# A change to a kernel

A Trainium2 kernel in raw Bass. Each change is traced through the code before it is run; then its result is given, and at the end why.

## The inputs

The reference program's inputs, by name, type and shape:

~~~text
L0_attn_x: float32 [4, 1024, 128]
L0_attn_conv_w: float32 [3, 128]
L0_attn_W_bc: float32 [128, 32]
L0_attn_b_bc: float32 [32]
L0_attn_W_dt: float32 [128, 8]
L0_attn_b_dt: float32 [8]
L0_attn_W_dtp: float32 [8, 128]
L0_attn_b_dtp: float32 [128]
L0_attn_A_log: float32 [128, 16]
L0_attn_Dcoeff: float32 [128]
L0_ffn_w_gate: float32 [352, 128]
L0_ffn_w_up: float32 [352, 128]
L0_ffn_w_down: float32 [128, 352]
~~~

## The kernel

This version passes the check below. Parts that the changes do not touch are left out, as marked.

~~~python
import concourse.bass as bass
from concourse import mybir
from contextlib import ExitStack
fp32 = mybir.dt.float32
bf16 = mybir.dt.bfloat16
u16 = mybir.dt.uint16
ALU = mybir.AluOpType
ACT = mybir.ActivationFunctionType
AX = mybir.AxisListType
BATCH, LENGTH, D = 4, 1024, 128
N = 16
RANK = 8
INNER = 352
UNIT = 512
UNITS = BATCH * LENGTH // UNIT
TILES = UNIT // 128
# ... lines 17 to 21 left out
BLOCK = 16
# ... lines 23 to 43 left out
AT = {
# ... lines 45 to 48 left out
    "act variance": 10, "act y": 11, "act x square": 7, "act h square": 7, "dve db": (15, 3, 7, 11), "pool dtx": 1,
    "dve tiles": (GROUPS, GROUPS, GROUPS + 1, GROUPS + 1),
    "dve x quant": {0: (4, False), 1: (5, True), 2: (5, False), 5: (9, False)},
    "dve h quant": {0: (1, False), 1: (4, False), 2: (5, True), 5: (8, False)}, "pool x norm": 3, "pool xq": 8,
    "pool h norm": 4, "pool h sum": 13, "pool h codes": 15, "pool hq": GROUPS,
# ... lines 54 to 64 left out
POOL_CODES = 2
# ... lines 66 to 73 left out
    def at(self, each, more=0):
        return self.first * each + more
# ... lines 76 to 87 left out
class Order:
# ... lines 89 to 92 left out
    def mark(self, instruction):
        self.n += 1
        return instruction.then_inc(self.semaphore, 1)
# ... lines 96 to 101 left out
def build(nc, x, conv_w, w_bc, b_bc, w_dt, b_dt, w_dtp, b_dtp, a_log, dcoeff, w_gate, w_up, w_down, out):
# ... lines 103 to 106 left out
    with ctx:
# ... lines 108 to 136 left out
        WCOLS = 2 * 3 * D + INNER
# ... lines 138 to 157 left out
        xq = sb("xq", [128, TILES, D])
# ... lines 159 to 164 left out
        class Quant:
            def __init__(self, blocks, rows):
                self.amax, self.scale, self.inv = blocks
                self.norm, self.magic, self.square = rows
# ... lines 169 to 176 left out
        qh = quant_buffers("qh", TILES * INNER)
# ... lines 178 to 198 left out
        ps_b = pb("ps_b", [128, UNIT])
        ps_y = pb("ps_y", [128, UNIT])
        ps_prep = pb("ps_prep", [128, UNIT])
        ps_f1 = pb("ps_f1", [128, 512])
        ps_f2 = pb("ps_f2", [128, 512])
        def tail_quant(i, norm):
            return Quant([tail_amax[:, i, :, 0:TAIL_PAIR], tail_blocks[:, i, 0, :], tail_blocks[:, i, 1, :]],
                         [norm, tail_magic[:, i, 0:INNER // 2].bitcast(bf16), tail_square[:, i, :, 0:TAIL_LINE]])
        def lines(t):
            return t.rearrange("p (a k) -> p a k", k=TAIL_LINE)
        near_gate = (ps_f1, ps_b, ps_decay[2], ps_f1)
        near_up = (ps_f2, ps_decay[0], ps_decay[1], ps_f2)
        last_r, last_r_twin, last_x_norm, last_scale = ps_decay[0], ps_y, ps_b, ps_y[:, 0:TILES * D // BLOCK]
        last_gate = (ps_f1, ps_b, ps_y, ps_decay[0])
        last_up = (ps_f2, ps_decay[2], ps_f2, ps_decay[2])
        last_turn = (ps_decay[1], ps_decay[2], ps_decay[2], ps_decay[1])
        last_order = (0, 1, 3, 2)
        last_down = (ps_f1, ps_f2, ps_y, ps_decay[0])
# ... lines 217 to 228 left out
        def gate_bank(f, i):
            return near_gate[i] if f.first == UNITS - 2 else (ps_f1, ps_f2)[i % 2]
        def up_bank(f, i):
            return near_up[i] if f.first == UNITS - 2 else (ps_f1, ps_f2)[i % 2]
# ... lines 233 to 275 left out
        end_y = sem("end_y")
        rstd_done = [sem(f"rstd_done{n}") for n in range(2)]
# ... lines 278 to 318 left out
        h_sum_done = sem("h_sum_done")
# ... lines 320 to 399 left out
        def _(act):
# ... lines 401 to 418 left out
            def head(a):
                act.wait_ge(prep_mm, 1)
                nc.scalar.activation(x_feat[0][:, 1:UNIT + 1], ps_prep[:], ACT.Copy).then_inc(prep_evac, PREP_EVAC)
# ... lines 422 to 427 left out
                for n in range(STATES):
                    rows = slice(n * E, (n + 1) * E)
# ... lines 430 to 434 left out
                nc.scalar.activation(dtx[:, 0, :], ps_prep[:], ACT.Softplus, bias=bz[:]).then_inc(dt_out, 1)
# ... lines 436 to 451 left out
            def setup_weights(slot):
                if slot == 7:
# ... lines 454 to 456 left out
                    nc.scalar.activation(up_t[:], ps_f2[:, 0:INNER], ACT.Copy, scale=CODE_SCALE).then_inc(wt_taken, 1)
# ... lines 458 to 462 left out
            def x_of(a, o):
# ... lines 464 to 466 left out
                nc.scalar.activation(x_feat[o][:, 1:UNIT + 1], ps_prep[:], ACT.Copy).then_inc(prep_evac, 1)
            def u_of(a, o):
# ... lines 469 to 471 left out
                nc.scalar.activation(u_feat[o][:], ps_prep[:], ACT.Silu).then_inc(u_done, 1)
            def dt_of(a):
# ... lines 474 to 477 left out
                nc.scalar.activation(dtx[:, 0, :], ps_prep[:], ACT.Softplus, bias=bz[:]).then_inc(dt_out, 1)
            def c_of(a, o, m):
# ... lines 480 to 482 left out
                nc.scalar.activation(c_rep[o][:, m, :], ps_prep[:], ACT.Identity,
# ... lines 484 to 503 left out
            def variance(u, n, tile, out=None):
                if u.beyond(1):
                    act.wait_ge(rstd_done[n], u.at(1))
# ... lines 507 to 510 left out
            def rstd_of(u, n):
# ... lines 512 to 515 left out
                nc.scalar.activation(rstd[:], log_var[:], ACT.Exp, scale=-0.5).then_inc(rstd_done[n], 1)
# ... lines 517 to 529 left out
            def x1_of(f):
                act.wait_ge(rstd_done[0], f.at(1, 1))
# ... lines 532 to 537 left out
            def square_x(f, norm):
# ... lines 539 to 541 left out
                nc.scalar.activation(x_square[:, 0:TILES * D // BLOCK, 0:BLOCK], blocked(norm[:]), ACT.Square,
                                     scale=SQUARE_SCALE).then_inc(x_square_done, 1)
            def square_h(g):
                act.wait_ge(h_norm_done, g.at(1, 1))
                nc.scalar.activation(qh.magic[:], qh.norm[:], ACT.Square, scale=SQUARE_SCALE).then_inc(h_square_done, 1)
# ... lines 547 to 559 left out
            def normalised(h, o, tile, n=1, uses=0):
                act.wait_ge(rstd_done[n], h.at(1, 1 + uses))
# ... lines 562 to 567 left out
            def step(b, a, s, f, g, h, p):
                first = not s.beyond(1)
                for k in range(GROUPS):
# ... lines 571 to 587 left out
                    if f is not None and k == AT["act x square"]:
                        square_x(f, qx.norm)
                    if g is not None and k == AT["act h square"]:
                        square_h(g)
                    if h is not None:
                        down(h, 1 - p, k, ps_f2, True)
# ... lines 594 to 603 left out
            def tail(f, g, h, p):
# ... lines 605 to 611 left out
                def square(i):
                    if i in in_bank:
                        act.wait_ge(end_norm, in_bank.index(i) + 1)
                    else:
                        act.wait_ge(last_norm, i)
                    nc.scalar.activation(last_q[i].square, lines(last_q[i].norm), ACT.Square,
                                         scale=SQUARE_SCALE).then_inc(last_square[i], 1)
                def evacuate(i):
                    act.wait_ge(last_turned, last_order.index(i) + 1)
                    nc.scalar.activation(tail_hq_t[:, i, :], last_turn[i][:, 0:3 * 128], ACT.Copy).then_inc(last_evac, 1)
                def y_of_last(i):
                    return last_down[i][:, 0:D]
                def variance_of_last(i):
                    act.wait_ge(last_down_mm, last_order.index(i) + 1)
                    act.wait_ge(rstd_done[0], f.at(1, 1))
                    nc.scalar.activation(squares[0][:, i], y_of_last(i), ACT.Square, scale=D ** -0.5,
                                         accum_out=norm_bufs[0][0][:, i:i + 1]).then_inc(last_var, 1)
                def finish(n):
                    var, log_var, rstd = (t[:, 2 * n:2 * n + 2] for t in norm_bufs[0])
                    act.wait_ge(last_var, 2 * n + 2)
                    nc.scalar.activation(log_var, var, ACT.Ln, bias=eps[:, 0:1]).then_inc(last_ln, 1)
                    act.wait_ge(last_ln, n + 1)
                    nc.scalar.activation(rstd, log_var, ACT.Exp, scale=-0.5).then_inc(last_rstd, 1)
                    act.wait_ge(last_rstd, n + 1)
                    if n == 0:
                        act.wait_ge(stored[p], f.nth(16))
                    for j in range(2 * n, 2 * n + 2):
                        last = nc.scalar.activation(y_out[p][:, j * D:(j + 1) * D], y_of_last(j), ACT.Copy,
                                                    scale=norm_bufs[0][2][:, j:j + 1])
                    last.then_inc(last_y, 1)
                gate(g, NEAR["act tiles"] + 2)
                gate(g, NEAR["act tiles"] + 3)
                act.wait_ge(sum_done, f.at(SETS, SETS))
                nc.scalar.activation(r_feat[:], ps_y[:], ACT.Copy).then_inc(res_done, 1)
                act.wait_ge(last_r_mm, 2)
                variance(f, 0, r_of_last)
                square_x(f, last_x_norm)
                down(h, p, AT["act hq"], ps_prep)
                down(h, p, AT["act hq"] + 1, ps_decay[2])
                down(h, p, AT["act hq"] + 2, ps_prep)
                act.wait_ge(rstd_done[0], f.at(1, 1))
                act.wait_ge(down_mm, f.at(4, 4 - 4 * X1))
                for i in range(TILES):
                    last = nc.scalar.activation(x1[f.first % X1][:, i, :], r_of_last(i), ACT.Copy,
                                                scale=norm_bufs[0][2][:, i:i + 1])
                last.then_inc(x1_done, 1)
                half = TILES * INNER // 2
                act.wait_ge(h_norm_done, g.at(1, 1))
                nc.scalar.activation(qh.magic[:, 0:half], qh.norm[:, 0:half], ACT.Square,
                                     scale=SQUARE_SCALE).then_inc(h_square_done, 1)
                act.wait_ge(last_x_mm, 1)
                nc.scalar.activation(xq_t[:], last_r[:], ACT.Copy).then_inc(xq_evac, 1)
                nc.scalar.activation(qh.magic[:, half:2 * half], qh.norm[:, half:2 * half], ACT.Square,
                                     scale=SQUARE_SCALE).then_inc(h_square_done, 1)
                for i in range(TILES):
                    silu(i)
                square(0)
                tables(EXP_LN)
                square(1)
                down(g, 1 - p, AT["act hq"], ps_b)
                down(g, 1 - p, AT["act hq"] + 1, ps_y)
# ... lines 673 to 686 stand in the diff
                finish(1)
            head(Unit(0))
            run(step, tail)
        @block.gpsimd
        def _(pool):
            nc.gpsimd.memset(ident[:], 0.0).then_inc(masks, 1)
            pool.wait_ge(masks, 1)
            nc.gpsimd.affine_select(out=ident[:], in_=ident[:], compare_op=ALU.not_equal, fill=1.0, base=0,
                                    pattern=[[-1, 128]], channel_multiplier=1).then_inc(masks, 1)
            nc.gpsimd.memset(power[:], -0.5).then_inc(masks, 1)
            nc.gpsimd.memset(eps[:], EPS).then_inc(masks, 1)
            pool.wait_ge(masks, 4)
            order_x, order_h = Order(pool, x_code_order, POOL_CODES), Order(pool, h_code_order, POOL_CODES)
            def times_c(s, j, p):
                pool.wait_ge(scan_done, s.at(GROUPS, 2 * j + 2))
                if j % SET_PAIRS == 0 and not s.beyond(1):
                    pool.wait_ge(head_c_done, j // SET_PAIRS + 1)
                elif j == 0:
                    pool.wait_ge(prep_evac, s.at(PREP_EVAC, PREP_EVAC))
                if j % SET_PAIRS == 0 and (s.beyond(1) or j >= PRODUCTS):
                    pool.wait_ge(sum_done, s.at(SETS, (j - PRODUCTS) // SET_PAIRS + 1))
                nc.gpsimd.tensor_tensor(in_turn(product[:, j % PRODUCTS]), in_turn(groups(s, 2 * j, 2)),
                                        in_turn(over(c_rep[p][:, j // SET_PAIRS, :], 2)),
                                        ALU.mult).then_inc(product_done, 1)
            def dtx_of(a, o):
                pool.wait_ge(dt_out, a.at(1, 1))
                for c in range(QUADS):
                    pool.wait_ge(dt_in[c], a.at(16 * STATES))
                nc.gpsimd.tensor_tensor(dtx[:, 1, :], dtx[:, 0, :], x_feat[o][:, 1:UNIT + 1], ALU.mult).then_inc(dtx_done, 1)
            def norm_of(f):
                var, var_eps, rstd = norm_bufs[0]
                pool.wait_ge(var_done[0], f.at(1, 1))
                nc.gpsimd.tensor_tensor(var_eps[:], var[:], eps[:], ALU.add).then_inc(norm_order, 1)
                pool.wait_ge(norm_order, 1)
                nc.gpsimd.tensor_tensor(rstd[:], var_eps[:], power[:], ALU.pow).then_inc(rstd_done[0], 1)
            def code_sum(order, u, b, width, magic_done):
                order.unit(u)
                pool.wait_ge(magic_done, u.at(1, 1))
                order.mark(nc.gpsimd.tensor_tensor(b.norm[:, 0:width], b.norm[:, 0:width], b.magic[:, 0:width], ALU.add))
            def code_sub(order, b, width):
                order.need()
                order.mark(nc.gpsimd.tensor_tensor(b.magic[:, 0:width], b.norm[:, 0:width], b.magic[:, 0:width],
                                                   ALU.subtract))
            def gate(f, slot):
                if slot == AT["pool x norm"]:
                    pool.wait_ge(x_inv_done, f.at(1, 1))
                    nc.gpsimd.tensor_tensor(blocked(qx.norm[:]), blocked(flat(x1[f.first % X1][:])),
                                            spread_out(qx.inv[:, 0:TILES * D // BLOCK]), ALU.mult).then_inc(x_norm_done, 1)
                if slot == AT["pool xq"]:
                    code_sum(order_x, f, qx, TILES * D, x_magic_done)
                    code_sub(order_x, qx, TILES * D)
                    order_x.need()
                    if f.beyond(1):
                        pool.wait_ge(gate_mm, f.at(2 + TILES, 2 - 2 - TILES))
                    nc.gpsimd.tensor_tensor(blocked(flat(xq[:])), blocked(qx.magic[:, 0:TILES * D]),
                                            spread_out(qx.scale[:, 0:TILES * D // BLOCK]), ALU.mult).then_inc(xq_done, 1)
            def quant(g, slot):
                if slot == AT["pool h norm"]:
                    pool.wait_ge(h_inv_done, g.at(1, 1))
                    nc.gpsimd.tensor_tensor(blocked(qh.norm[:]), blocked(flat(hidden[:])),
                                            spread_out(qh.inv[:]), ALU.mult).then_inc(h_norm_done, 1)
                if slot == AT["pool h sum"]:
                    code_sum(order_h, g, qh, TILES * INNER, h_magic_done)
                if slot == AT["pool h codes"]:
                    code_sub(order_h, qh, TILES * INNER)
                if slot == AT["pool hq"]:
                    order_h.need()
                    if g.beyond(1):
                        pool.wait_ge(down_mm, g.at(4, -1))
                    nc.gpsimd.tensor_tensor(blocked(flat(hq[:])), blocked(qh.magic[:]),
                                            spread_out(qh.scale[:]), ALU.mult).then_inc(hq_done, 1)
            def step(b, a, s, f, g, h, p):
                for k in range(GROUPS):
                    if a is not None and k == prep_places(a)["pool dtx"]:
                        dtx_of(a, 1 - p)
                    if s is not None and k % 2 and (a is not None or k < GROUPS - QUADS):
                        times_c(s, k // 2, p)
                    if g is not None:
                        quant(g, k)
                    if a is None and k == GROUPS - 1 and AT["pool hq"] >= GROUPS:
                        quant(g, AT["pool hq"])
                    if h is not None:
                        quant(h, k + GROUPS)
                    if f is not None:
                        gate(f, k)
            def tail(f, g, h, p):
                def normalise(i):
                    pool.wait_ge(last_inv, i)
                    nc.gpsimd.tensor_tensor(blocked(last_q[i].norm), blocked(hidden[:, i, :]),
                                            spread_out(last_q[i].inv), ALU.mult).then_inc(last_norm, 1)
                def code(i):
                    q = last_q[i]
                    order_last.unit(Unit(i - 1))
                    pool.wait_ge(last_magic, i)
                    order_last.mark(nc.gpsimd.tensor_tensor(q.norm, q.norm, q.magic, ALU.add))
                    order_last.need()
                    order_last.mark(nc.gpsimd.tensor_tensor(q.magic, q.norm, q.magic, ALU.subtract))
                    order_last.need()
                    nc.gpsimd.tensor_tensor(blocked(tail_hq[:, i]), blocked(q.magic), spread_out(q.scale),
                                            ALU.mult).then_inc(last_hq, 1)
                order_last = Order(pool, last_code_order, POOL_CODES)
# ... lines 788 to 798 stand in the diff
                code(1)
                code(2)
                pool.wait_ge(end_y, 4)
                pool.wait_ge(y_done, h.at(1, 1))
                nc.gpsimd.tensor_tensor(norm_bufs[1][2][:], norm_bufs[1][0][:], power[:],
                                        ALU.pow).then_inc(rstd_done[1], 1)
            def head():
                norm, magic = qh.norm[:, 0:WCOLS], qh.magic[:, 0:WCOLS]
                pool.wait_ge(w_magic_done, 1)
                nc.gpsimd.tensor_tensor(norm, norm, magic, ALU.add).then_inc(w_code_order, 1)
                pool.wait_ge(w_code_order, 1)
                nc.gpsimd.tensor_tensor(norm, norm, magic, ALU.subtract).then_inc(w_code_order, 1)
                pool.wait_ge(w_code_order, 2)
                nc.gpsimd.tensor_tensor(blocked(wquant), blocked(norm), spread_out(qh.scale[:, 0:WCOLS // BLOCK]),
                                        ALU.mult).then_inc(wq_ready, 1)
            head()
            run(step, tail)
        @block.vector
        def _(dve):
            setup = Order(dve, setup_order, 0)
            codes = Order(dve, code_order, 0)
            codes.unit(Unit(0))
            order_g = Order(dve, gate_order, DVE_GATE)
            order_q = Order(dve, quant_order, DVE_QUANT)
            setup.unit(Unit(0))
            setup.mark(nc.vector.memset(x_feat[0][:, 0:1], 0.0))
            setup.mark(nc.vector.memset(x_feat[1][:, UNIT + 1:UNIT + 2], 0.0))
            setup.mark(nc.vector.memset(wraw[96:128, 2 * D:3 * D], 0.0))
            setup.mark(nc.vector.memset(wraw[96:128, 5 * D:6 * D], 0.0))
            setup.mark(nc.vector.memset(qx.amax[:], 1.0))
            setup.mark(nc.vector.memset(x_square[:, TILES * D // BLOCK, :], 0.0))
            dve.wait_ge(masks, 2)
            dve.wait_ge(taps_in, 16)
            nc.vector.tensor_scalar(half_taps[:], taps[:], 0.5, None, ALU.mult).then_inc(conv_order, 1)
            nc.vector.tensor_scalar(center[:], ident[:], 1.0 / D, None, ALU.subtract)
            nc.vector.tensor_reduce(out=gather[:], in_=ident[:].rearrange("p (n e) -> p e n", n=STATES),
                                    axis=AX.X, op=ALU.add)
            dve.wait_ge(conv_order, 1)
            dve.wait_ge(prep_evac, PREP_EVAC)
            nc.vector.tensor_scalar(conv_0, x_feat[0][:, 1:UNIT + 1], half_taps[:, 1:2], None,
                                    ALU.mult).then_inc(conv_order, 1)
            dve.wait_ge(conv_order, 2)
            nc.vector.scalar_tensor_tensor(out=conv_0, in0=x_feat[0][:, 0:UNIT], scalar=half_taps[:, 0:1], in1=conv_0,
                                           op0=ALU.mult, op1=ALU.add).then_inc(conv_order, 1)
            dve.wait_ge(conv_order, 3)
            dve.wait_ge(halo_in[0], 16)
            nc.vector.scalar_tensor_tensor(out=conv_0, in0=x_feat[0][:, 2:UNIT + 2], scalar=half_taps[:, 2:3], in1=conv_0,
                                           op0=ALU.mult, op1=ALU.add).then_inc(conv_done, 1)
            dve.wait_ge(z_weights, 1)
            nc.vector.tensor_copy(wz[:], ps_f1[:, 0:D]).then_inc(z_ready, 1)
            nc.vector.tensor_tensor(bz[:], ps_f1[:, D:D + 1], bdtp[:], ALU.add).then_inc(z_ready, 1)
            dve.wait_ge(conv_done, 1)
            dve.wait_ge(tanh_done, 1)
            nc.vector.scalar_tensor_tensor(out=u_feat[0][:], in0=tanh_c[:], scalar=1.0, in1=conv_0,
                                           op0=ALU.add, op1=ALU.mult).then_inc(u_done, 1)
            dve.wait_ge(vec_in, 16 * 3)
            for n in range(STATES):
                rows = slice(n * E, (n + 1) * E)
                setup.mark(nc.vector.tensor_copy(bbc_rep[rows].rearrange("p k m -> p (k m)"),
# ... lines 858 to 862 left out
            setup.mark(nc.vector.tensor_scalar(dskip1[:], dskip[:], 1.0, None, ALU.add))
# ... lines 864 to 869 left out
            def quant_op(n, src, dst, b, width, twice=1.0):
                blocks = width // BLOCK
                wide = b is qx or b is qh and width == TILES * INNER
                amax = b.amax[:].rearrange("p a r -> p (a r)") if b is qh else b.amax
                magic, norm = b.magic[:, 0:width], b.norm[:, 0:width]
                if n == 0 and wide:
                    return rows_of_amax(b, src, slice(0, blocks // ROW))
                if n == 0 and b.square is not None:
# ... lines 878 to 885 left out
                if n == 1 and b.square is not None:
# ... lines 887 to 893 left out
                if n == 3:
                    return nc.vector.tensor_tensor(blocked(norm), blocked(src), spread_out(b.inv[:, 0:blocks]),
                                                   ALU.mult)
                if n == 4:
                    high = norm.bitcast(u16).rearrange("p (w two) -> p w two", two=2)[:, :, 1]
                    return nc.vector.tensor_scalar(magic.bitcast(u16), high, EXPONENT, None, ALU.bitwise_and)
                if n == 5:
                    return nc.vector.tensor_scalar(magic, magic, 1.0, MAGIC, ALU.max, ALU.mult)
                if n == 9:
                    square, to = (x_square[:, :, 0:BLOCK], blocked(b.magic[:, 0:width + BLOCK])) if b is qx \
                        else (b.magic[:], b.magic[:]) if b.square is None else (b.square, lines(b.magic))
                    return nc.vector.tensor_scalar(to, square, MAGIC_LOW, MAGIC_HIGH, ALU.add, ALU.min)
                if n == 6:
                    return nc.vector.tensor_tensor(norm, norm, magic, ALU.add)
                if n == 7:
                    return nc.vector.tensor_tensor(norm, norm, magic, ALU.subtract)
                return nc.vector.tensor_tensor(blocked(dst), blocked(norm), spread_out(b.scale[:, 0:blocks]),
                                               ALU.mult)
            def head():
# ... lines 913 to 918 left out
                for n in range(6):
                    setup.need()
                    last = quant_op(n, wraw, wquant, qh, WCOLS)
                    if n < 5:
                        setup.mark(last)
                    else:
                        last.then_inc(w_magic_done, 1)
            def half_times_b(part):
                cs = slice(2 * part, 2 * part + 2)
# ... lines 928 to 930 left out
                nc.vector.scalar_tensor_tensor(
                    out=db[0][:, cs], in0=over(ps_b[:], 2), scalar=bbc_rep[:, 0, 0:1], in1=dt_rep[0][:, cs, 1, :],
                    op0=ALU.add, op1=ALU.mult).then_inc(db_done if part else db_half, 1)
            def times_b(s, m, p):
# ... lines 935 to 940 left out
                nc.vector.scalar_tensor_tensor(
                    out=db[m % DB][:], in0=over(ps_b[:], QUADS), scalar=bbc_rep[:, 0, m:m + 1], in1=dt_rep[p][:, :, 1, :],
# ... lines 943 to 962 left out
            def gate(f, slot, early):
                src = flat(x1[f.first % X1][:])
                for n in [n for n, place in AT["dve x quant"].items() if place == (slot, early)]:
# ... lines 966 to 982 left out
                    else:
                        order_g.mark(last)
# ... lines 985 to 989 left out
            def quant(g, slot, early):
                for n in [n for n, place in AT["dve h quant"].items() if place == (slot, early)]:
# ... lines 992 to 1000 left out
                    last = quant_op(9 if n == 5 else n, flat(hidden[:]), None, qh, TILES * INNER, HIDDEN_SCALE)
# ... lines 1002 to 1006 left out
                    else:
                        order_q.mark(last)
            def times_last_c(s, k):
# ... lines 1010 to 1013 left out
                nc.vector.scalar_tensor_tensor(
                    out=product[:, j % PRODUCTS, k % 2, :], in0=ps_prep[:], scalar=bbc_rep[:, 1, SETS - 1:SETS],
# ... lines 1016 to 1039 left out
            def tail(f, g, h, p):
                src, most = flat(hidden[:]), (TILES - 1) * INNER // BLOCK // ROW
                def first_amax_of_hidden():
                    order_q.unit(g)
                    dve.wait_ge(hidden_done, g.at(TILES, TILES - 1))
                    rows_of_amax(qh, src, slice(0, most))
                def last_amax_of_hidden():
                    gate(g, NEAR["dve tiles"][TILES - 1], False)
                    dve.wait_ge(hidden_done, g.at(TILES, TILES))
                    order_q.mark(rows_of_amax(qh, src, slice(most, TILES * INNER // BLOCK // ROW)))
                def scale_of_hidden():
                    dve.wait_ge(hq_done, g.at(1))
                    order_q.need()
                    order_q.mark(quant_op(1, None, None, qh, TILES * INNER, HIDDEN_SCALE))
                    order_q.need()
                    quant_op(2, None, None, qh, TILES * INNER, HIDDEN_SCALE).then_inc(h_inv_done, 1)
                def sum_of_hidden(cols, n):
                    dve.wait_ge(h_square_done, g.at(1, n))
                    nc.vector.tensor_scalar(qh.magic[:, cols], qh.magic[:, cols], MAGIC_LOW, MAGIC_HIGH,
                                            ALU.add, ALU.min).then_inc(h_magic_done, 1)
                    dve.wait_ge(h_magic_done, g.at(1, n))
                    nc.vector.tensor_tensor(qh.norm[:, cols], qh.norm[:, cols], qh.magic[:, cols],
                                            ALU.add).then_inc(h_sum_done, 1)
                x_inv = qx.inv[:, 0:TILES * D // BLOCK]
                def norm_of_x():
# ... lines 1065 to 1067 left out
                    order_g.mark(quant_op(0, last_r_twin[:], None, qx, TILES * D))
                    order_g.need()
                    order_g.mark(quant_op(1, None, None, qx, TILES * D))
# ... lines 1071 to 1077 left out
                    codes.mark(nc.vector.tensor_scalar(
                        last_scale.rearrange("p (a r) -> p a r", r=ROW), qx.amax[:, 0:lines_of_x, 0:ROW],
                        1.0 / (6.0 * TIE_DOWN), 1e-12, ALU.mult, ALU.max))
                def codes_of_x():
                    x_scale = x_inv
                    dve.wait_ge(x_square_done, f.at(1, 1))
                    quant_op(9, None, None, qx, TILES * D).then_inc(x_magic_done, 1)
                    dve.wait_ge(rstd_done[0], f.at(1, 1))
                    codes.need()
                    codes.mark(nc.vector.tensor_tensor(
                        x_scale.rearrange("p (q b) -> p q b", q=TILES),
                        last_scale.rearrange("p (q b) -> p q b", q=TILES),
                        norm_bufs[0][2][:].rearrange("p (q a) -> p q a", a=1).broadcast_to([128, TILES, D // BLOCK]),
                        ALU.mult))
                    dve.wait_ge(x_magic_done, f.at(1, 1))
                    codes.mark(nc.vector.tensor_tensor(last_x_norm[:], last_x_norm[:], qx.magic[:, 0:TILES * D], ALU.add))
                    codes.need()
                    codes.mark(nc.vector.tensor_tensor(last_x_norm[:], last_x_norm[:], qx.magic[:, 0:TILES * D],
                                                       ALU.subtract))
                    codes.need()
                    dve.wait_ge(gate_mm, f.at(2 + TILES, 2 - 2 - TILES))
                    nc.vector.tensor_tensor(blocked(flat(xq[:])), blocked(last_x_norm[:]), spread_out(x_scale),
                                            ALU.mult).then_inc(xq_done, 1)
                def held(i):
                    return last_q[i].norm if i in in_bank else hidden[:, i, :]
                def hidden_of_last(i):
                    dve.wait_ge(last_silu, i + 1)
                    dve.wait_ge(last_up_mm, i + 1)
                    nc.vector.tensor_tensor(held(i), hidden[:, i, :], last_up[i][:, 0:INNER],
                                            ALU.mult).then_inc(last_hidden, 1)
                    dve.wait_ge(last_hidden, i + 1)
                    codes.mark(quant_op(0, held(i), None, last_q[i], INNER, HIDDEN_SCALE))
                    codes.need()
                    codes.mark(quant_op(1, None, None, last_q[i], INNER, HIDDEN_SCALE))
                    codes.need()
                    last = quant_op(2, None, None, last_q[i], INNER, HIDDEN_SCALE)
                    if i in in_bank:
                        codes.mark(last)
                    else:
                        last.then_inc(last_inv, 1)
                def norm_of_last(i):
                    codes.need()
                    quant_op(3, held(i), None, last_q[i], INNER).then_inc(end_norm, 1)
                def magic_of_last(i):
                    dve.wait_ge(last_square[i], 1)
                    quant_op(9, None, None, last_q[i], INNER, HIDDEN_SCALE).then_inc(last_magic, 1)
                def codes_of_last(i):
                    dve.wait_ge(last_square[i], 1)
                    dve.wait_ge(end_norm, in_bank.index(i) + 1)
                    codes.mark(quant_op(9, None, None, last_q[i], INNER, HIDDEN_SCALE))
                    for n in (6, 7):
                        codes.need()
                        codes.mark(quant_op(n, None, None, last_q[i], INNER, HIDDEN_SCALE))
                    codes.need()
                    quant_op(8, None, tail_hq[:, i], last_q[i], INNER).then_inc(end_hq, 1)
                def y_of_near():
                    var, _, rstd = norm_bufs[1]
                    bank, o = ps_b[:], 1 - p
                    dve.wait_ge(down_mm, g.at(4, 4))
                    nc.vector.tensor_copy(qx.norm[:], bank).then_inc(end_y, 1)
                    dve.wait_ge(end_y, 1)
                    nc.vector.tensor_tensor(flat(xq[:]), qx.norm[:], qx.norm[:], ALU.mult).then_inc(end_y, 1)
                    dve.wait_ge(end_y, 2)
                    dve.wait_ge(rstd_done[1], g.at(1))
                    nc.vector.tensor_reduce(out=var[:], in_=xq[:], axis=AX.X, op=ALU.add).then_inc(end_y, 1)
                    dve.wait_ge(end_y, 3)
                    nc.vector.tensor_scalar(var[:], var[:], 1.0 / D, EPS, ALU.mult, ALU.add).then_inc(end_y, 1)
                    dve.wait_ge(end_y, 4)
                    dve.wait_ge(rstd_done[1], g.at(1, 1))
                    dve.wait_ge(stored[o], g.nth(16))
                    dve.wait_ge(y_done, h.at(1, 1))
                    nc.vector.tensor_tensor(
                        y_out[o][:].rearrange("p (q d) -> p q d", q=TILES), qx.norm[:].rearrange("p (q d) -> p q d", q=TILES),
                        rstd[:].rearrange("p (q a) -> p q a", a=1).broadcast_to([128, TILES, D]),
                        ALU.mult).then_inc(y_done, 1)
                times_last_c(f, GROUPS - 1)
                for i in range(TILES - 1):
                    gate(g, NEAR["dve tiles"][i], False)
                first_amax_of_hidden()
                last_amax_of_hidden()
                norm_of_x()
                scale_of_hidden()
                codes_of_x()
                for i in range(2):
                    sum_of_hidden(slice(i * TILES * INNER // 2, (i + 1) * TILES * INNER // 2), i + 1)
                hidden_of_last(0)
                norm_of_last(0)
                hidden_of_last(1)
                codes_of_last(0)
                hidden_of_last(2)
                magic_of_last(1)
                hidden_of_last(3)
                norm_of_last(3)
                magic_of_last(2)
                codes_of_last(3)
                y_of_near()
            head()
            half_times_b(0)
            run(step, tail)
        @block.tensor
        def _(pe):
            pe.wait_ge(masks, 2)
            def head(a):
                pe.wait_ge(x_in[0], 16)
                for i in range(TILES):
                    last = nc.tensor.transpose(ps_prep[:, i * 128:(i + 1) * 128], x_tok[0][:, i, :], ident[:])
                last.then_inc(prep_mm, 1)
                pe.wait_ge(z_in, 16 * 4)
                nc.tensor.matmul(ps_f1[:, 0:D], wdt_t, wdtp, start=True, stop=True)
                nc.tensor.matmul(ps_f1[:, D:D + 1], wdtp, bdt[:], start=True, stop=True).then_inc(z_weights, 1)
                pe.wait_ge(prep_evac, PREP_EVAC)
                pe.wait_ge(z_ready, 2)
                pe.wait_ge(u_done, 1)
                nc.tensor.matmul(ps_prep[:], wz[:], u_feat[0][:], start=True, stop=True).then_inc(prep_mm, PREP_MM - 1)
                pe.wait_ge(selectors, 1)
                spread_b(a, 0, 0)
                for m in range(3):
                    c_of_first(m)
            def c_of_first(m):
                if m:
                    pe.wait_ge(head_c_done, m)
                nc.tensor.matmul(ps_y[:], wbc_rep[:, 1, m], u_feat[0][:], start=True, stop=True).then_inc(head_c, 1)
            def setup_weights(slot):
                if slot == 6:
                    pe.wait_ge(wq_ready, 1)
                    pe.wait_ge(z_ready, 2)
                    for i, bank in enumerate((ps_f1, ps_f2)):
# ... lines 1205 to 1231 left out
            def prep(a, o, slot):
                at = prep_places(a)
                if slot == at["pe x"]:
# ... lines 1235 to 1238 left out
                    for i in range(TILES):
                        last = nc.tensor.transpose(ps_prep[:, i * 128:(i + 1) * 128], x_tok[o][:, i, :], ident[:])
                    last.then_inc(prep_mm, 1)
                if slot in at["pe conv"]:
# ... lines 1243 to 1247 left out
                    for tap in ((0, 1, 2)[i:] if len(at["pe conv"]) == i + 1 else (i,)):
                        last = nc.tensor.matmul(ps_prep[:], tap_diag[:, tap], x_feat[o][:, tap:tap + UNIT],
# ... lines 1250 to 1252 left out
                if slot == at["pe z"]:
                    pe.wait_ge(u_done, a.at(1, 1))
                    nc.tensor.matmul(ps_prep[:], wz[:], u_feat[o][:], start=True, stop=True).then_inc(prep_mm, 1)
            def c_of(a, o, m):
# ... lines 1257 to 1260 left out
                nc.tensor.matmul(ps_prep[:], wbc_rep[:, 1, m], u_feat[o][:], start=True, stop=True).then_inc(prep_mm, 1)
            def spread_b(u, m, o):
                if u.beyond(1) or m:
                    pe.wait_ge(db_done, u.at(SETS, m))
                nc.tensor.matmul(ps_b[:], wbc_rep[:, 0, m], u_feat[o][:], start=True, stop=True).then_inc(b_mm, 1)
            def gate(f, slot):
# ... lines 1267 to 1276 left out
                if f.first == UNITS - 2 and places(f)["pe xq"] - 4 <= slot < places(f)["pe xq"]:
                    pe.wait_ge(x1_done, f.at(1, 1))
                    unread(ps_f1, 2)
# ... lines 1280 to 1294 left out
            def gate_of(f, i):
# ... lines 1296 to 1303 left out
                nc.tensor.matmul((ps_f1, ps_f2)[i % 2][:, 0:INNER], xq_t[:, i * 128:(i + 1) * 128], gate_t[:],
                                 start=True, stop=True).then_inc(gate_mm, 1)
            def up_of(f, i):
                pe.wait_ge(*((silu_done, f.at(TILES, 3 + i)) if i < 2 else (hidden_done, f.at(TILES, i - 1))))
                nc.tensor.matmul((ps_f1, ps_f2)[i % 2][:, 0:INNER], xq_t[:, i * 128:(i + 1) * 128], up_t[:],
                                 start=True, stop=True).then_inc(up_mm, 1)
            def unread(bank, n):
                for _ in range(n):
                    nc.tensor.matmul(bank[:, 0:INNER], ident[:], gate_t[:], start=True, stop=True)
# ... lines 1313 to 1334 left out
            def down(h, slot, bank, bank_free=None, turned=0):
# ... lines 1336 to 1347 left out
                if slot in AT["pe down"]:
                    n = AT["pe down"].index(slot)
                    each = TILES // len(AT["pe down"])
                    for i in range(n * each, (n + 1) * each):
                        down_tile(h, i, bank)
            def down_tile(h, i, bank):
                if i == 0:
                    pe.wait_ge(hq_evac, h.at(3, 3))
                last = project(bank, slice(i * D, (i + 1) * D), x1[h.first % X1][:, i, :],
                               lambda j, rows: hq_t[0:rows, j, i * 128:(i + 1) * 128])
                if i == TILES - 1:
                    last.then_inc(down_mm, 1)
            def step(b, a, s, f, g, h, p):
                first = not s.beyond(1)
                for k in range(GROUPS):
# ... lines 1363 to 1383 left out
                    if h is not None:
                        down(h, k, ps_f2, (hidden_done, g.at(TILES, TILES)) if k == AT["pe hq"] else None)
# ... lines 1386 to 1395 left out
            def tail(f, g, h, p):
# ... lines 1397 to 1399 left out
                        pe.wait_ge(last_product, c + 1)
                        last = nc.tensor.matmul(ps_y[c * E:(c + 1) * E, :], gather[:],
                                                product[:, (m * SET_PAIRS + c // 2) % PRODUCTS, c % 2, :],
                                                start=False, stop=True)
                    last.then_inc(sum_done, 1)
                def r_of_last():
                    pe.wait_ge(res_done, f.at(1, 1))
                    pe.wait_ge(hidden_done, g.at(TILES, 2))
                    for bank in (last_r_twin, last_r):
                        for i in range(TILES):
                            last = nc.tensor.matmul(bank[:, i * D:(i + 1) * D], r_feat[:, i * 128:(i + 1) * 128],
                                                    center[:], start=True, stop=True)
                        last.then_inc(last_r_mm, 1)
                def x_of_last():
                    pe.wait_ge(x1_done, f.at(1, 1))
                    pe.wait_ge(xq_done, f.at(1, 1))
                    for i in range(TILES):
                        last = nc.tensor.transpose(last_r[:, i * 128:(i + 1) * 128], xq[:, i, :], ident[:])
                    last.then_inc(last_x_mm, 1)
                def gate_of_last(i):
                    gate_free = ((silu_done, f.at(TILES)), (xq_done, f.at(1, 1)), (xq_done, f.at(1, 1)),
                                 (xq_evac, f.at(1, 1)))[i]
                    if i == 0:
                        pe.wait_ge(xq_evac, f.at(1, 1))
                    pe.wait_ge(*gate_free)
                    nc.tensor.matmul(last_gate[i][:, 0:INNER], xq_t[:, i * 128:(i + 1) * 128], gate_t[:],
                                     start=True, stop=True).then_inc(last_gate_mm, 1)
                def up_of_last(i):
                    up_free = ((hidden_done, f.at(TILES)), (silu_done, f.at(TILES)), (last_hidden, 1), (last_hidden, 2))[i]
                    pe.wait_ge(*up_free)
                    nc.tensor.matmul(last_up[i][:, 0:INNER], xq_t[:, i * 128:(i + 1) * 128], up_t[:],
                                     start=True, stop=True).then_inc(last_up_mm, 1)
                def turn(i):
                    if i in in_bank:
                        pe.wait_ge(end_hq, in_bank.index(i) + 1)
                    else:
                        pe.wait_ge(last_hq, i)
                    pe.wait_ge(*{0: (hidden_done, f.at(TILES)), 1: (last_hidden, TILES),
                                 3: (last_evac, 1), 2: (last_evac, 2)}[i])
                    for j, (start, rows) in enumerate(CHUNKS):
                        last = nc.tensor.transpose(last_turn[i][0:rows, j * 128:(j + 1) * 128],
                                                   tail_hq[:, i, start:start + rows], ident[:])
                    last.then_inc(last_turned, 1)
                def project_tile(i):
                    pe.wait_ge(last_evac, last_order.index(i) + 1)
                    if i == 1:
                        pe.wait_ge(last_hidden, 3)
                    project(last_down[i], slice(0, D), x1[f.first % X1][:, i, :],
                            lambda j, rows: tail_hq_t[0:rows, i, j * 128:(j + 1) * 128]).then_inc(last_down_mm, 1)
                near_up_of(g, 2)
                sum_of_last()
                near_up_of(g, 3)
                r_of_last()
                down(h, AT["pe hq"], ps_prep, (last_product, QUADS))
                down(h, AT["pe hq"] + 1, ps_decay[2], (silu_done, f.at(TILES, -1)), 1)
                pe.wait_ge(silu_done, f.at(TILES))
# ... lines 1456 to 1463 stand in the diff
                gate_of_last(2)
                gate_of_last(3)
                up_of_last(2)
                down_tile(h, 1, ps_prep)
                up_of_last(3)
                down_tile(h, 2, ps_prep)
                down_tile(h, 3, ps_prep)
                down(g, AT["pe hq"], ps_b, (last_silu, 2))
                down(g, AT["pe hq"] + 1, ps_y, (last_silu, 3), 1)
# ... lines 1473 to 1482 stand in the diff
                project_tile(3)
                project_tile(2)
            head(Unit(0))
            run(step, tail)
_INS = ['L0_attn_x', 'L0_attn_conv_w', 'L0_attn_W_bc', 'L0_attn_b_bc', 'L0_attn_W_dt', 'L0_attn_b_dt',
        'L0_attn_W_dtp', 'L0_attn_b_dtp', 'L0_attn_A_log', 'L0_attn_Dcoeff', 'L0_ffn_w_gate', 'L0_ffn_w_up',
        'L0_ffn_w_down']
def kernel(**inputs):
    import numpy as _np
    import concourse.bacc as _bacc
    from concourse.bass_utils import run_bass_kernel_spmd as _run
    nc = _bacc.Bacc("TRN2", target_bir_lowering=False, num_devices=1)
    arrays, args = {}, []
    for name in _INS:
        a = _np.ascontiguousarray(inputs[name])
        arrays[f"in_{name}"] = a
        args.append(nc.dram_tensor(f"in_{name}", a.shape, mybir.dt.from_np(a.dtype), kind="ExternalInput").ap())
    args.append(nc.dram_tensor("out_0", (BATCH, LENGTH, D), fp32, kind="ExternalOutput").ap())
    build(nc, *args)
    r = _run(nc, [arrays], core_ids=[0])
    return r.results[0]["out_0"]
~~~

## The check

Each version is built for the chip and then run in the instruction-level simulator with its race detector on. The run must end, and the outputs must be finite and agree with the reference within bounds. A version can fail by a data race, a semaphore race, a deadlock, NaN or inf, wrong values, a read of memory that it has not written, or a refusal by the build. The simulator fills memory that was never written with NaN and refuses most reads of bytes that still belong to an earlier tile.

## Change 1, to the kernel above

~~~diff
--- before.py
+++ after.py
@@ -673,14 +673,14 @@
                 evacuate(0)
                 square(2)
                 down(g, 1 - p, AT["act hq"] + 2, ps_b)
+                square(3)
                 down(h, p, AT["act variance"], ps_prep, True, xq)
-                square(3)
+                evacuate(1)
+                variance_of_last(0)
                 down(h, p, AT["act y"], ps_prep)
-                variance_of_last(0)
-                evacuate(1)
-                variance_of_last(1)
                 evacuate(3)
                 evacuate(2)
+                variance_of_last(1)
                 finish(0)
                 variance_of_last(3)
                 variance_of_last(2)
@@ -788,11 +788,8 @@
                 norm_of(f)
                 quant(g, AT["pool h norm"])
                 order_h.unit(g)
-                for i in range(2):
-                    cols = slice(i * TILES * INNER // 2, (i + 1) * TILES * INNER // 2)
-                    pool.wait_ge(h_sum_done, i + 1)
-                    last = nc.gpsimd.tensor_tensor(qh.magic[:, cols], qh.norm[:, cols], qh.magic[:, cols], ALU.subtract)
-                order_h.mark(last)
+                pool.wait_ge(h_sum_done, 2)
+                order_h.mark(nc.gpsimd.tensor_tensor(qh.magic[:], qh.norm[:], qh.magic[:], ALU.subtract))
                 quant(g, AT["pool hq"])
                 normalise(1)
                 normalise(2)
@@ -1456,8 +1453,10 @@
                 pe.wait_ge(hidden_done, f.at(TILES))
                 unread(ps_f1, 2)
                 down(h, AT["pe hq"] + 2, ps_prep, None, 1)
+                unread(ps_f2, 2)
                 down_tile(h, 0, ps_prep)
                 x_of_last()
+                unread(ps_f2, 2)
                 for i in range(2):
                     gate_of_last(i)
                     up_of_last(i)
@@ -1473,10 +1472,11 @@
                 turn(0)
                 down(g, AT["pe hq"] + 2, ps_b, None, 1)
                 project_tile(0)
-                for i in range(3):
+                for i in range(2):
                     down_tile(g, i, ps_b)
                 turn(1)
-                down_tile(g, 3, ps_b)
+                for i in range(2, TILES):
+                    down_tile(g, i, ps_b)
                 turn(3)
                 project_tile(1)
                 turn(2)
~~~

### Trace

1. The diff in order, without judgement.
   - ACT tail: `square(3)` moves ahead of `down(h, p, AT["act variance"], ps_prep, True, xq)`. `evacuate(1)` moves ahead of `variance_of_last(0)` and the h output, and `variance_of_last(1)` moves behind `evacuate(2)`. Touched: last_square, last_evac, last_var, xq, ps_prep, ps_decay, ps_f1, ps_f2.
   - Pool tail: two half-width subtracts on qh.magic become one, behind `h_sum_done` 2.
   - PE tail: two `unread(ps_f2, 2)` are added.
   - PE tail: g's down tiles are split 2+2 around `turn(1)`, formerly 3+1.

2. Units: eight units of 512, so f=7, g=6, h=5. Can the added `unread` overwrite a bank still being read? near_up[3] is ps_f2, and DVE reads it for near tile 3. PE has already executed `pe.wait_ge(hidden_done, f.at(TILES))`, value 28, which equals g.at(4,4), the fourth near product. The next use is last_up[0] with start=True, later on the same PE queue. Matmuls complete in program order, and both unread pairs stand behind that wait.

3. Pool: DVE increments h_sum_done after each half, and the new wait takes 2. The full-width operands are the union of the halves. One `order_h.mark` remains, as before, so the following `order_h.need()` sees an unchanged count.

4. Evacuation counts: the order stays 0,1,3,2, matching last_order. `evacuate(1)` needs last_turned 2. `turn(1)` needs last_hq 1 and last_hidden 4. Pool `code(1)` needs last_magic 1, from square(1), earlier on ACT. last_hidden 4 needs `up_of_last(3)`, which waits last_hidden 2. None of these needs h's variance or y, so no cycle appears.

5. Does early `square(3)` block? It needs end_norm 2, from `norm_of_last(3)`. DVE's waits before that are square(0), square(1), silu and up matmuls, all issued earlier than ACT's square(3). DVE then takes square(2), also earlier. It closes. `finish(0)` waits last_var 2, supplied by variance_of_last(0) and (1), both ahead of it. `project_tile(1)` needs last_evac 2, which is supplied before `variance_of_last(1)`.

6. PE split: with `for i in range(2)`, tiles 0 and 1 precede turn(1), then 2 and 3. Tile 3 still gives down_mm its final increment, value g.at(4,4)=28. ps_b slices are disjoint. g's transposes were evacuated under `pe.wait_ge(hq_evac, h.at(3, 3))`, here called with g.

7. The moved h variance is handed xq. `variance(u, n, tile, out=None)` takes an output buffer, so the ACT squares of h appear to land in xq; the body of ACT's `down` is left out. Who else writes xq? In y_of_near, DVE does `nc.vector.tensor_tensor(flat(xq[:]), qx.norm[:], qx.norm[:], ALU.mult)` and then reduces xq. What puts this behind the ACT write?

8. Before the change, ACT issued variance(h) and then square(3). DVE's codes_of_last(3) has `dve.wait_ge(last_square[i], 1)` and precedes y_of_near. The Trainium skill's PSUM page says the ScalarE queue is strict FIFO, so that wait carried the order. After the change square(3) is issued before variance(h), and its increment says nothing of the later write.

9. Remaining waits before the DVE xq write are `down_mm` 28, end_y 1, and the earlier last_square waits. PE ahead of g's tile 3: project_tile(0) waits last_evac 1, from evacuate(0), before variance(h). down_tile(g,0) waits g's hq_evac, also from ACT work before variance(h). turn(1) waits last_hq 1 and last_hidden 4, which come through Pool and DVE from square(0) and square(1) at most. turn(3) follows tile 3. The PE never waits on evacuate(1), which would come after the variance, before down_mm 28.

10. `dve.wait_ge(rstd_done[1], g.at(1))` would prove h's variance complete, but it stands after the xq square and protects only the reduce and `var`. So DVE's xq write and ACT's xq write are unordered. If ACT writes last, the reduce takes h's squares in place of g's.

11. The other xq user, x_of_last, still finishes before both: DVE and ACT work through last_x_mm and the gates. PSUM moves elsewhere hold: turn(1) on ps_decay[2] waits last_hidden 4, and turn(3) on ps_decay[1] waits last_evac 1.

12. Weighing: the queues, counts and unread banks close. The lost edge is on xq, where square(3) used to stand behind variance(h). The forecast is a data race on xq between ACT's h variance output and DVE's near-tile square, reported before any wrong value. The remaining doubt is the unseen handling of the xq argument.

Verdict before the run: it fails with a data race (chance of passing: 12 in 100).

### Result

The version failed with a data race.

~~~text
RaceCondition: Single-core race (core 0)
WRITE(xq) without proper synchronization with prior op WRITE(xq) which is Activation instruction #423, but this WRITE is only synchronized with Activation instructions through #422.
Prior Instruction I-1157 : ACT Activation wait:S[rstd_done1]>=5 out=[dt.float32@xq_set:[[512, 128], [1, 128]], dt.float32@var1_set:[[4, 128], [1, 1]]] in=[dt.float32@ps_prep_set:[[512, 128], [1, 128]], 0, 0.08838834764831845, 0] func=ActivationFunctionType.Square 
Current Instruction I-2561 : DVE TensorTensor wait:S[end_y]>=1 out=[dt.float32@xq_set:[[512, 128], [1, 512]]] in=[dt.float32@qx_norm_set:[[512, 128], [1, 512]], dt.float32@qx_norm_set:[[512, 128], [1, 512]]] op=AluOpType.mult  update:S[end_y]++1
~~~

## Trying a fix

Steps 7 to 10 found this fault. ACT #423 is one of h's variance squares, I-1157, writing xq; the DVE multiply I-2561 is ordered only through #422. The existing `rstd_done[1]` wait must precede that multiply, which keeps the early `square(3)`.

~~~diff
--- before.py
+++ after.py
@@ -1134,7 +1134,7 @@
                     nc.vector.tensor_copy(qx.norm[:], bank).then_inc(end_y, 1)
                     dve.wait_ge(end_y, 1)
+                    dve.wait_ge(rstd_done[1], g.at(1))
                     nc.vector.tensor_tensor(flat(xq[:]), qx.norm[:], qx.norm[:], ALU.mult).then_inc(end_y, 1)
                     dve.wait_ge(end_y, 2)
-                    dve.wait_ge(rstd_done[1], g.at(1))
                     nc.vector.tensor_reduce(out=var[:], in_=xq[:], axis=AX.X, op=ALU.add).then_inc(end_y, 1)
                     dve.wait_ge(end_y, 3)
~~~

`g.at(1)` is 6, reached when h's rstd, which follows all four variance squares, is done. The DVE write to xq then comes after them, and the reduce stays covered. No count changes. Nothing printed waits for `end_y` 2 before `end_y` 4, so the earlier wait should close no cycle. What remains is a second race from the earlier `square(3)` or the moved variances, whose buffers are partly left out. Chance of passing: 86 in 100.

The patched version passed the check.

The run confirms that the check accepts the order with the moved wait, and that no second race showed; the patched version was not run on a chip. It cures the fault and keeps every hunk of the change. Given up is the overlap of the multiply with h's rstd. The forecast's "Nothing printed waits for `end_y` 2" is false: DVE does, in `dve.wait_ge(end_y, 2)`. That rstd follows all four squares was a guess at left-out lines.

## Why change 1 failed

The rule is the race detector's: two writes of the same bytes on different engines need a semaphore path. Before the change, `last_square[3]` gave that path through the queue order of step 8. The moved wait counts the Exp of h's rstd, which likely depends on the squares through left-out lines. A chip is exposed too: the Trainium skill's page "Trainium Architecture — The Big Picture" states that engines synchronise only through semaphores. No chip run shows it.

The trace in hindsight. The forecast was right. Steps 7 to 10 decided it. Step 11 is false in "The other xq user, x_of_last": `codes_of_x` also writes xq on DVE, before `xq_done`. That write is ordered, since `x_of_last` waits `xq_done` and ACT waits `last_x_mm` 1. Steps 5, 7 and 10 leaned on left-out lines: the contents of `in_bank`, the body of ACT's `down`, and what h's rstd waits for. The message settles only the point of step 7, and with it the doubt in step 12: it shows the Square with xq as output.

To carry over. When a signalling instruction is moved ahead of another on the same in-order queue, find every wait on its semaphore and check whether a later access to any buffer relied on that wait to cover the instruction now behind it.
